# A change to a kernel

A Trainium2 kernel in Tile for eight cores. Each change is traced through the code before it is run; then its result is given, and at the end why.

## The inputs

From the reference program:

~~~python
kernel_name = 'mk_decoder_postln_d1_seqx_r8_822bce'
~~~

The reference program's inputs, by name, type and shape, before any split over the cores:

~~~text
x: bfloat16 [4, 256, 256]
ctx_1024: bfloat16 [4, 256, 128]
L0_attn_wq: bfloat16 [256, 256]
L0_attn_wk: bfloat16 [256, 64]
L0_attn_wv: bfloat16 [256, 64]
L0_attn_wo: bfloat16 [256, 256]
L0_xattn_Wq: bfloat16 [128, 128]
L0_xattn_bq: bfloat16 [128]
L0_xattn_Wk: bfloat16 [128, 128]
L0_xattn_bk: bfloat16 [128]
L0_ffn_Wr: bfloat16 [8, 256]
L0_ffn_Wg: bfloat16 [8, 176, 256]
L0_ffn_Wu: bfloat16 [8, 176, 256]
L0_ffn_Wd: bfloat16 [8, 256, 176]
L0_ffn_Wsg: bfloat16 [352, 256]
L0_ffn_Wsu: bfloat16 [352, 256]
L0_ffn_Wsd: bfloat16 [256, 352]
~~~

## The kernel

This version passes the check below.

~~~python
import numpy as np
import concourse.bass as bass
from concourse import mybir
from concourse.libnrt import (
    TRN2_NUM_CORES_PER_NODE,
    PhysicalAddress,
    get_dma_mask_from_physical,
    logical_to_physical_core_id,
)
F32 = mybir.dt.float32
BF = mybir.dt.bfloat16
FH = mybir.dt.float16
ALU = mybir.AluOpType
ACTF = mybir.ActivationFunctionType
AX = mybir.AxisListType
ALL = ("core_a", "core_b", "hbm")
PAIR = ("core_a", "core_b")
def _chip(logical, node):
    first = logical - logical % 8
    return [logical_to_physical_core_id(first + r, node, trn_type="TRN2") for r in range(8)], logical % 8
def _gather_plan():
    node = range(TRN2_NUM_CORES_PER_NODE)
    alike = [logical_to_physical_core_id(k, 0, trn_type="TRN2") for k in node] == [logical_to_physical_core_id(k, 1, trn_type="TRN2") for k in node]
    return TRN2_NUM_CORES_PER_NODE * (1 if alike else 4)
def _route(arm):
    cores, rank = _chip(arm.logical, arm.node_id_4)
    masks = [get_dma_mask_from_physical(core, cores[0]) for core in cores]
    return rank, PhysicalAddress.from_phys(cores[0]), masks[rank], sum(bin(m).count("1") for m in masks)
def input_shard_spec():
    return {
        "x": (PAIR, None, None),
        "ctx_1024": (PAIR, None, None),
        "L0_ffn_Wg": (ALL, None, None),
        "L0_ffn_Wu": (ALL, None, None),
        "L0_ffn_Wd": (ALL, None, None),
        "L0_ffn_Wsg": (ALL, None),
        "L0_ffn_Wsu": (ALL, None),
        "L0_ffn_Wsd": ("hbm", PAIR),
    }
def _constants():
    return _masks().transpose(1, 0, 2).reshape(128, 256)
def _masks():
    out = np.zeros((2, 128, 2, 64), np.float32)
    key, i = np.arange(128)[:, None], np.arange(64)[None, :]
    for h in range(2):
        out[h, :, 0] = -30000.0 * (key > 64 * h + i)
        out[h, :, 1] = -30000.0 * (128 + key > 64 * (3 - h) + i)
    return (out.view(np.uint32) >> 16).astype(np.uint16).reshape(2, 128, 128)
def kernel(tc, ins, outs):
    nc = tc.nc
    with (
        tc.sbuf_pool(name="sb", bufs=1) as sb,
        tc.psum_pool(name="ps", bufs=1) as ps,
        tc.manual_schedule(),
    ):
        _body(tc, nc, sb, ps, ins, outs[0])
def _body(tc, nc, sb, ps, ins, out):
    cst_d = nc.inline_tensor(_constants(), name="cst")
    bank = ps.tile([128, 8, 512], F32, name="bank")
    def pt(b, shape, dt=F32, n=1, at=0):
        size = int(np.prod(shape[1:]))
        v = bank[0:shape[0], b:b + n].rearrange("p b n -> p (b n)")
        if dt != F32:
            v = v.bitcast(dt)
        v = v[:, at:at + size]
        if len(shape) > 2:
            names = "abcde"[:len(shape) - 1]
            v = v.rearrange(f"p ({' '.join(names)}) -> p {' '.join(names)}", **{k: int(s) for k, s in zip(names, shape[1:])})
        return v
    mtab = sb.tile([128, 2, 128], BF, name="mtab")
    xn = sb.tile([128, 2, 256], BF, name="xn")
    wk = sb.tile([128, 2, 64], BF, name="wk")
    wq = sb.tile([128, 2, 256], BF, name="wq")
    wv = sb.tile([128, 2, 64], BF, name="wv")
    gun = sb.tile([110, 2, 2, 256], BF, name="gun")
    dn = sb.tile([128, 2, 2, 88], BF, name="dn")
    dns = sb.tile([128, 88], BF, name="dns")
    ctx = sb.tile([128, 2, 128], BF, name="ctx")
    xw = sb.tile([128, 2, 128], BF, name="xw")
    xb = sb.tile([128, 2], BF, name="xb")
    wo = sb.tile([128, 2, 256], BF, name="wo")
    wr = sb.tile([8, 256], BF, name="wr")
    nc.sync.dma_start(out=xn[:], in_=ins["x"][0].rearrange("(t p) d -> p t d", p=128))
    nc.scalar.dma_start(out=wk[:], in_=ins["L0_attn_wk"][:, :].rearrange("(c p) n -> p c n", p=128))
    nc.sync.dma_start(out=wq[:], in_=ins["L0_attn_wq"][:, :].rearrange("(c p) n -> p c n", p=128))
    nc.scalar.dma_start(out=mtab[:].rearrange("p h n -> p (h n)"), in_=cst_d[:, :].bitcast(BF))
    nc.sync.dma_start(out=ctx[:], in_=ins["ctx_1024"][0].rearrange("(t p) c -> p t c", p=128))
    nc.scalar.preload_act_table(ACTF.Exp)
    nc.sync.dma_start(out=xw[:, 0], in_=ins["L0_xattn_Wq"][:, :])
    nc.sync.dma_start(out=xw[:, 1], in_=ins["L0_xattn_Wk"][:, :])
    nc.sync.dma_start(out=wv[:], in_=ins["L0_attn_wv"][:, :].rearrange("(c p) n -> p c n", p=128))
    idb = sb.tile([128, 128], BF, name="idb")
    jk = sb.tile([128, 512], BF, name="jk")
    mhalf = sb.tile([128, 1], F32, name="mhalf")
    idh = sb.tile([128, 128], FH, name="idh")
    vaug = sb.tile([128, 2, 8, 9], BF, name="vaug")
    p0 = sb.tile([128, 8, 4, 128], BF, name="p0")
    p1 = sb.tile([128, 8, 4, 128], BF, name="p1")
    every = sb.tile([128, 8, 256], BF, name="every")
    cen = sb.tile([128, 2, 256], FH, name="cen")
    nc.gpsimd.memset(idb[:], 1.0)
    nc.gpsimd.affine_select(out=idb[:], in_=idb[:], compare_op=ALU.is_equal, fill=0.0, base=0, pattern=[[-1, 128]], channel_multiplier=1)
    for u, (we, ws) in enumerate((("L0_ffn_Wg", "L0_ffn_Wsg"), ("L0_ffn_Wu", "L0_ffn_Wsu"))):
        nc.sync.dma_start(out=gun[0:88, u], in_=ins[we][0].rearrange("(j p) d -> p j d", p=88))
        nc.gpsimd.dma_start(out=gun[88:110, u], in_=ins[ws][:, :].rearrange("(j p) d -> p j d", p=22))
    nc.gpsimd.dma_start(out=xb[:, 0:1], in_=ins["L0_xattn_bq"][:].unsqueeze(1))
    nc.gpsimd.dma_start(out=xb[:, 1:2], in_=ins["L0_xattn_bk"][:].unsqueeze(1))
    for s in range(2):
        nc.gpsimd.dma_start(out=wo[64 * s:64 * s + 64], in_=ins["L0_attn_wo"][128 * s:128 * s + 128, :].rearrange("(c p) n -> p c n", p=64))
    for c in range(2):
        nc.sync.dma_start(out=dn[:, c], in_=ins["L0_ffn_Wd"][0, c * 128:(c + 1) * 128, :].rearrange("p (j f) -> p j f", j=2))
    nc.sync.dma_start(out=dns[:], in_=ins["L0_ffn_Wsd"][:, :])
    nc.gpsimd.dma_start(out=wr[:], in_=ins["L0_ffn_Wr"][:, :])
    nc.vector.memset(jk[:], 0.0)
    nc.vector.memset(mhalf[:], -0.5)
    rmask = sb.tile([128, 4], F32, name="rmask")
    rmf = sb.tile([128, 4, 128], BF, name="rmf")
    nc.vector.tensor_reduce(rmask[:], idb[:].rearrange("p (g r d) -> p r g d", g=4, r=4), AX.XY, ALU.add)
    nc.vector.tensor_copy(rmf[:], rmask[:].unsqueeze(2).to_broadcast([128, 4, 128]))
    nc.vector.tensor_copy(idh[:], idb[:])
    nc.vector.memset(vaug[:], 1.0)
    nc.vector.memset(p1[:, :, :, 0:64], 0.0)
    nc.gpsimd.memset(cen[:], -1.0 / 256)
    pid = nc.vector.partition_id()
    half = pid % 2
    nmsk = sb.tile([128, 2, 64], BF, name="nmsk")
    def warm(dst, n, cols=512):
        for _ in range(n):
            nc.tensor.matmul(dst[:, 0:cols], lhsT=jk[:, 0:128], rhs=jk[:, 0:cols], start=True, stop=True)
    xT = sb.tile([128, 2, 256], BF, name="xT")
    xTq = sb.tile([128, 2, 128], BF, name="xTq")
    jb = pt(7, [128, 512])
    warm(jb, 4)
    xt_ps = [pt(2, [128, 256], BF), pt(3, [128, 256], BF)]
    for c in range(2):
        for t in range(2):
            nc.tensor.transpose(xt_ps[c][:, t * 128:(t + 1) * 128], xn[:, t, c * 128:(c + 1) * 128], idb[:])
    warm(jb, 1)
    wkd = sb.tile([128, 2, 8, 4, 8], BF, name="wkd")
    msk = sb.tile([128, 2, 64], BF, name="msk")
    nc.vector.tensor_copy(wkd[:].rearrange("p c g r d -> p (c g) r d"),
                          wk[:].rearrange("p c (g d) -> p (c g) d", d=8).unsqueeze(2).to_broadcast([128, 16, 4, 8]))
    nc.scalar.copy(xT[:, 0], xt_ps[0])
    nc.vector.tensor_copy(xT[:, 1], xt_ps[1])
    nc.vector.tensor_copy(xTq[:, :, 0:64], xT[:, :, bass.ds(half * 64, 64)])
    nc.vector.tensor_copy(xTq[:, :, 64:128], xT[:, :, bass.ds(192 - half * 64, 64)])
    kT = sb.tile([128, 2, 256], BF, name="kT")
    qT = sb.tile([128, 2, 128], BF, name="qT")
    qx = sb.tile([128, 2, 4, 128], BF, name="qx")
    k_ps = [pt(4, [128, 256]), pt(5, [128, 256])]
    q_ps = [pt(0, [128, 256]), pt(1, [128, 256])]
    def qproj(t):
        for c in range(2):
            nc.tensor.matmul(q_ps[t], lhsT=wq[:, c, t * 128:(t + 1) * 128], rhs=xT[:, c], start=c == 0, stop=c == 1)
    def kproj(t):
        for c in range(2):
            nc.tensor.matmul(k_ps[t], lhsT=wkd[:, c, 4 * t:4 * t + 4].rearrange("p g r d -> p (g r d)"), rhs=xT[:, c], start=c == 0, stop=c == 1)
        nc.scalar.copy(kT[:, t], k_ps[t])
    def qcopy(t):
        nc.vector.tensor_copy(qT[:, t, 0:64], q_ps[t][:, bass.ds(half * 64, 64)])
        nc.vector.tensor_copy(qT[:, t, 64:128], q_ps[t][:, bass.ds(192 - half * 64, 64)])
    def qmask(t):
        nc.vector.tensor_tensor(qx[:, t], qT[:, t:t + 1].to_broadcast([128, 4, 128]), rmf[:], ALU.mult)
    qproj(0)
    kproj(0)
    qproj(1)
    kproj(1)
    qcopy(0)
    qmask(0)
    nc.vector.tensor_copy(nmsk[:].rearrange("p s q -> p (s q)"), mtab[:, bass.ds(half, 1)].rearrange("p o n -> p (o n)"))
    qcopy(1)
    for t in range(2):
        nc.gpsimd.tensor_tensor(cen[:, t, t * 128:(t + 1) * 128], cen[:, t, t * 128:(t + 1) * 128], idh[:], ALU.add)
    nc.gpsimd.tensor_scalar(msk[:], nmsk[:], -1.0, None, ALU.is_ge)
    scale = 1.0 / np.sqrt(8.0)
    def s0(b0, ga, masked=True):
        s = pt(b0, [128, 2, 512], n=2)
        for i in range(2):
            if masked:
                nc.tensor.matmul(s[:, i].rearrange("p (r q) -> p r q", r=4)[:, :, 0:64], lhsT=idb[:], rhs=nmsk[:, 0:1].to_broadcast([128, 4, 64]),
                                 start=True, stop=False, skip_group_check=True)
        for i in range(2):
            g = ga + i
            t, b = g // 4, 32 * (g % 4)
            nc.tensor.matmul(s[:, i], lhsT=kT[b:b + 32, t, 0:128], rhs=qx[b:b + 32, t].rearrange("p r q -> p (r q)"),
                             start=not masked, stop=True, skip_group_check=masked)
        nc.scalar.activation(p0[:, ga:ga + 2].rearrange("p g r q -> p (g r q)"), s.rearrange("p g n -> p (g n)"), ACTF.Exp, scale=scale)
    def s1(b0, ga, masked=True):
        s = pt(b0, [128, 2, 512], n=2)
        for i in range(2 if masked else 0):
            nc.tensor.matmul(s[:, i], lhsT=idb[:], rhs=nmsk[:, 1:2].to_broadcast([128, 8, 64]), start=True, stop=False, skip_group_check=True)
        for i in range(2):
            for t in range(2):
                b = 32 * ((ga + i) % 4)
                nc.tensor.matmul(s[:, i, t * 256:(t + 1) * 256], lhsT=kT[b:b + 32, t, 128:256], rhs=qx[b:b + 32, t, :, 64:128],
                                 start=not masked, stop=True, skip_group_check=masked)
        return s
    def m0(ga, eng):
        dst = p0[:, ga:ga + 2, :, 0:64].rearrange("p g r q -> p (g r) q")
        eng.tensor_tensor(dst, dst, msk[:, 0:1].to_broadcast([128, 8, 64]), ALU.mult)
    def m1(ga, i, eng):
        dst = p1[:, ga + i:ga + i + 5:4, :, 64:128]
        eng.tensor_tensor(dst, dst, msk[:, 1:2].unsqueeze(1).to_broadcast([128, 2, 4, 64]), ALU.mult)
    def e1(s, ga, i):
        dst = p1[:, ga + i:ga + i + 5:4, :, 64:128]
        nc.scalar.activation(dst, s[:, i].rearrange("p (t r q) -> p t r q", t=2, r=4), ACTF.Exp, scale=scale)
    po = [pt(2, [128, 16, 9]), pt(5, [128, 16, 9])]
    begun = set()
    def pv(g, kt):
        c = (g % 4) // 2
        src = p1 if kt else p0
        for r in range(4):
            slot = ((g // 4) * 2 + g % 2) * 4 + r
            nc.tensor.matmul(po[c][:, slot, :], lhsT=src[:, g, r, :], rhs=vaug[:, kt, g, :], start=c not in begun, stop=True, skip_group_check=True)
            begun.add(c)
    y = sb.tile([128, 2, 16, 8], FH, name="y")
    rec = sb.tile([128, 2, 16], F32, name="rec")
    yT = sb.tile([128, 2, 128], FH, name="yT")
    yt_ps = [pt(2, [128, 128], FH), pt(5, [128, 128], FH)]
    def norm(c):
        nc.vector.reciprocal(rec[:, c], po[c][:, :, 8])
        nc.vector.tensor_tensor(y[:, c], po[c][:, :, 0:8], rec[:, c].unsqueeze(2).to_broadcast([128, 16, 8]), ALU.mult)
    def ytr(c):
        nc.tensor.transpose(yt_ps[c], y[:, c].rearrange("p h d -> p (h d)"), idh[:])
        nc.vector.tensor_copy(yT[:, c], yt_ps[c])
    s0(6, 0, False)
    cT = sb.tile([128, 4, 128], BF, name="cT")
    ct_ps = [pt(2, [128, 2, 128], BF), pt(3, [128, 2, 128], BF)]
    for t in range(2):
        nc.tensor.transpose(ct_ps[0][:, t], ctx[:, t], idb[:])
    for t in range(2):
        nc.tensor.transpose(ct_ps[1][:, t], xw[:, t], idb[:])
    qmask(1)
    for i in range(2):
        nc.vector.tensor_copy(cT[:, 2 * i:2 * i + 2], ct_ps[i])
    m0(0, nc.gpsimd)
    s0(0, 4)
    wmg = sb.tile([128, 880], BF, name="wmg")
    wmd = sb.tile([88, 640], BF, name="wmd")
    wag = sb.tile([128, 8, 880], BF, name="wag")
    wad = sb.tile([88, 8, 640], BF, name="wad")
    qk = sb.tile([128, 2, 256], F32, name="qk")
    qk_ps = pt(3, [128, 2, 256])
    for i in range(2):
        nc.tensor.matmul(qk_ps[:, i], lhsT=cT[:, 2 + i], rhs=cT[:, 0:2].rearrange("p t n -> p (t n)"), start=True, stop=True)
    for i in range(2):
        nc.vector.tensor_scalar(qk[:, i], qk_ps[:, i], xb[:, i:i + 1], None, ALU.add)
    woT = sb.tile([128, 512], BF, name="woT")
    wot_ps = pt(7, [128, 512], BF)
    for d in range(2):
        for c in range(2):
            nc.tensor.transpose(wot_ps[:, d * 256 + c * 128:d * 256 + (c + 1) * 128], wo[:, c, d * 128:(d + 1) * 128], idb[:])
    sC = s1(4, 0, False)
    v_ps = pt(7, [128, 2, 64], at=264)
    for t in range(2):
        for c in range(2):
            nc.tensor.matmul(v_ps[:, t], lhsT=xT[:, c, t * 128:(t + 1) * 128], rhs=wv[:, c], start=c == 0, stop=c == 1)
    gu_ps = pt(2, [128, 2, 2, 2, 110], BF)
    for c in range(2):
        for u in range(2):
            for j in range(2):
                nc.tensor.transpose(gu_ps[:, c, u, j], gun[:, u, j, c * 128:(c + 1) * 128], idb[0:110, 0:110])
    nc.vector.tensor_copy(woT[:], wot_ps)
    nc.vector.tensor_copy(vaug[:, :, :, 0:8], v_ps.rearrange("p t (g d) -> p t g d", d=8))
    e1(sC, 0, 0)
    e1(sC, 0, 1)
    nc.vector.tensor_copy(wmg[:], gu_ps.rearrange("p c u j f -> p (c u j f)"))
    s0(0, 2, False)
    nmax = sb.tile([128, 2], F32, name="nmax")
    en_ps = [pt(6, [128, 256]), pt(7, [128, 256])]
    for m in range(2):
        nc.tensor.matmul(en_ps[m], lhsT=qk[:, 0, m * 128:(m + 1) * 128], rhs=qk[:, 1], start=True, stop=True)
        nc.vector.tensor_reduce(nmax[:, m:m + 1], en_ps[m], AX.X, ALU.max, negate=True)
    ex = sb.tile([128, 2, 256], FH, name="ex")
    esum = sb.tile([128, 2], F32, name="esum")
    erec = sb.tile([128, 2], F32, name="erec")
    cenr = sb.tile([128, 2, 256], FH, name="cenr")
    for m in range(2):
        nc.scalar.activation(ex[:, m], en_ps[m], ACTF.Exp, bias=nmax[:, m:m + 1], accum_out=esum[:, m:m + 1])
    s0(4, 6, False)
    m0(2, nc.vector)
    nc.vector.reciprocal(erec[:], esum[:])
    for m in range(2):
        nc.vector.tensor_scalar(cenr[:, m], cen[:, m], erec[:, m:m + 1], None, ALU.mult)
    sF = s1(0, 2)
    e1(sF, 2, 0)
    e1(sF, 2, 1)
    d_ps = pt(3, [88, 5, 128], BF)
    for j in range(2):
        for c in range(2):
            nc.tensor.transpose(d_ps[:, 2 * j + c], dn[:, c, j], idb[:])
    nc.tensor.transpose(d_ps[:, 4], dns[:], idb[:])
    wrT = sb.tile([128, 2, 8], BF, name="wrT")
    wr_ps = pt(3, [128, 2, 8], BF, at=640)
    for c in range(2):
        nc.tensor.transpose(wr_ps[:, c], wr[:, c * 128:(c + 1) * 128], idb[0:8, 0:8])
    nc.vector.tensor_copy(wmd[:], d_ps.rearrange("p j d -> p (j d)"))
    nc.vector.tensor_copy(wrT[:], wr_ps)
    m1(0, 0, nc.gpsimd)
    with tc.collective(replica_groups=[list(range(8))], shared_outs=[wag[:], wad[:]], sems=2) as cc:
        inc = cc.remote_dma_broadcast_einops(wag[:], wmg[:], remote_sem=cc.sems[0], repeat="R p f -> S p R f")
        cc.wait_inc(cc.sems[0], inc, acquire=[wag[:]])
        m1(0, 1, nc.gpsimd)
        inc = cc.remote_dma_broadcast_einops(wad[:], wmd[:], remote_sem=cc.sems[1], repeat="R p f -> S p R f")
        cc.wait_inc(cc.sems[1], inc, acquire=[wad[:]])
    wg_all = wag[:].rearrange("p r (c u j f) -> p r c u j f", c=2, u=2, j=2)
    wd_all = wad[:, :, 0:512].rearrange("p r (j d) -> p r j d", j=2)
    nc.gpsimd.memset(every[:], 0.0)
    for g in (0, 1, 4, 5):
        pv(g, 0)
    for g in (0, 4, 1, 5):
        pv(g, 1)
    norm(0)
    m0(6, nc.vector)
    attc = sb.tile([128, 2, 256], FH, name="attc")
    at_ps = [pt(6, [128, 256]), pt(7, [128, 256])]
    for n in range(2):
        for m in range(2):
            nc.tensor.matmul(at_ps[n], lhsT=ex[:, m, n * 128:(n + 1) * 128], rhs=cenr[:, m], start=m == 0, stop=m == 1)
    for n in range(2):
        nc.vector.tensor_tensor(attc[:, n], at_ps[n], cen[:, n], ALU.add)
    for g in (2, 3, 6, 7):
        pv(g, 0)
    for g in (2, 6, 3, 7):
        pv(g, 1)
    ytr(0)
    m2 = sb.tile([128, 2, 256], FH, name="m2")
    m2_ps = [pt(4, [128, 256]), pt(0, [128, 256])]
    norm(1)
    for c in range(2):
        for d in range(2):
            nc.tensor.matmul(m2_ps[c], lhsT=woT[:, d * 256 + c * 128:d * 256 + (c + 1) * 128], rhs=attc[:, d], start=d == 0, stop=d == 1)
    nc.scalar.copy(m2[:, 0], m2_ps[0])
    nc.vector.tensor_copy(m2[:, 1], m2_ps[1])
    nc.scalar.preload_act_table(ACTF.Silu)
    r2t_ps = pt(7, [128, 2, 128])
    r1_ps = pt(6, [128, 256])
    r2_ps = pt(3, [128, 256])
    def rmm1(c):
        nc.tensor.matmul(r1_ps, lhsT=yT[:, c], rhs=wo[:, c], start=False, stop=c == 1, skip_group_check=True)
    def rmm2(c):
        nc.tensor.matmul(r2_ps, lhsT=yT[:, c], rhs=m2[:, c], start=False, stop=c == 1, skip_group_check=True)
        for m in range(2):
            nc.tensor.matmul(r2t_ps[:, m], lhsT=m2[:, c, m * 128:(m + 1) * 128], rhs=yT[:, c], start=False, stop=c == 1, skip_group_check=True)
    ytr(1)
    for c in range(2):
        nc.tensor.matmul(r1_ps[:, c * 128:(c + 1) * 128], lhsT=xTq[:, c], rhs=idb[:], start=c == 0, stop=False, skip_group_check=True)
    for c in range(2):
        nc.tensor.matmul(r2_ps, lhsT=xTq[:, c], rhs=attc[:, c], start=c == 0, stop=False, skip_group_check=True)
    for m in range(2):
        for c in range(2):
            nc.tensor.matmul(r2t_ps[:, m], lhsT=attc[:, c, m * 128:(m + 1) * 128], rhs=xTq[:, c], start=m + c == 0, stop=False, skip_group_check=True)
    for c in range(2):
        rmm1(c)
    for c in range(2):
        rmm2(c)
    x2T = sb.tile([128, 2, 128], FH, name="x2T")
    sq = sb.tile([128, 256], BF, name="sq")
    var2 = sb.tile([128, 1], F32, name="var2")
    st = sb.tile([128, 6], F32, name="st")
    mv = sb.tile([128, 2], F32, name="mv")
    e1v = sb.tile([128, 1], F32, name="e1v")
    v2 = sb.tile([128, 1], F32, name="v2")
    e3 = sb.tile([128, 1], F32, name="e3")
    rstd = sb.tile([128, 1], F32, name="rstd")
    nc.vector.bn_stats(st[:], r1_ps)
    nc.scalar.activation(sq[:], r2_ps, ACTF.Square, scale=1.0 / 16, accum_out=var2[:])
    nc.scalar.copy(x2T[:], r2t_ps)
    nc.vector.bn_aggr(mv[:], st[:])
    nc.vector.tensor_scalar(e1v[:], mv[:, 1:2], 1e-5, 1e-5, ALU.add, ALU.mult)
    nc.vector.tensor_scalar(v2[:], var2[:], e1v[:], None, ALU.add)
    nc.gpsimd.tensor_tensor(rstd[:], v2[:], mhalf[:], ALU.pow)
    sg = sb.tile([128, 10, 176], BF, name="sg")
    hh = sb.tile([128, 10, 176], BF, name="hh")
    hs = hh[:, 8:10].rearrange("p s f -> p (s f)")
    wts = sb.tile([128, 8], F32, name="wts")
    dg = sb.tile([128, 4, 128], FH, name="dg")
    hT = sb.tile([88, 8, 2, 128], BF, name="hT")
    hsT = sb.tile([88, 4, 128], BF, name="hsT")
    dn_ps = r2_ps
    def gate(s, e):
        if e < 8:
            for c in range(2):
                nc.tensor.matmul(s[:, 0:352], lhsT=x2T[:, c], rhs=wg_all[:, e, c, :, :, 0:88], start=c == 0, stop=c == 1)
        else:
            for u in range(2):
                for c in range(2):
                    nc.tensor.matmul(s[:, 176 * u:176 * u + 176], lhsT=x2T[:, c], rhs=wg_all[:, 4 * (e - 8):4 * (e - 8) + 4, c, u, :, 88:110],
                                     start=c == 0, stop=c == 1)
    def gates(b, e):
        s = pt(b, [128, 2, 512], n=2)
        for i in range(2):
            gate(s[:, i], e + i)
        return s
    def silu(s, e):
        nc.scalar.activation(sg[:, e:e + 2], s[:, :, 0:176], ACTF.Silu, scale=rstd[:])
    def glu(s, e):
        nc.vector.tensor_tensor(hh[:, e:e + 2], sg[:, e:e + 2], s[:, :, 176:352], ALU.mult)
    def gluw(s, e):
        nc.vector.scalar_tensor_tensor(hh[:, e], sg[:, e], wts[:, e:e + 1], s[:, e % 2, 176:352], ALU.mult, ALU.mult)
    def tr(b, r0):
        t = pt(b, [88, 4, 128])
        for i in range(2):
            for j in range(2):
                nc.tensor.matmul(t[:, 2 * i + j], lhsT=hh[:, r0 + i, j * 88:(j + 1) * 88], rhs=dg[:, r0 + i] if r0 < 4 else idb[:], start=True, stop=True)
        return t
    def cp(t, r0, eng):
        eng(hT[:, r0:r0 + 2].rearrange("p r j q -> p (r j) q"), t)
    def down(r0):
        for i in range(2):
            for j in range(2):
                nc.tensor.matmul(dn_ps, lhsT=hT[:, r0 + i, j], rhs=wd_all[:, r0 + i, j], start=False,
                                 stop=(r0 + i == 7 and j == 1), skip_group_check=True)
    lg_ps = pt(2, [128, 8])
    for c in range(2):
        nc.tensor.matmul(lg_ps, lhsT=x2T[:, c], rhs=wrT[:, c], start=c == 0, stop=c == 1)
    s89 = gates(0, 8)
    s01 = gates(4, 0)
    s23 = gates(6, 2)
    top = sb.tile([128, 8], F32, name="top")
    dif = sb.tile([128, 8], F32, name="dif")
    sel = sb.tile([128, 8], F32, name="sel")
    th = sb.tile([128, 8], F32, name="th")
    den = sb.tile([128, 8], F32, name="den")
    ee = sb.tile([128, 8], F32, name="ee")
    ssum = sb.tile([128, 1], F32, name="ssum")
    nc.vector.max(top[:], lg_ps)
    nc.vector.tensor_scalar(dif[:], lg_ps, top[:, 0:1], 0.5, ALU.subtract, ALU.mult)
    nc.vector.tensor_scalar(sel[:], lg_ps, top[:, 1:2], None, ALU.is_ge)
    nc.vector.tensor_scalar(e3[:], v2[:], 1e-5, None, ALU.mult)
    nc.scalar.activation(th[:], dif[:], ACTF.Tanh, scale=rstd[:])
    silu(s89, 8)
    silu(s01, 0)
    silu(s23, 2)
    nc.vector.tensor_scalar(den[:], th[:], -1.0, 1.0, ALU.mult, ALU.add)
    nc.vector.reciprocal(den[:], den[:])
    nc.vector.scalar_tensor_tensor(ee[:], th[:], 1.0, den[:], ALU.add, ALU.mult, accum_out=ssum[:])
    glu(s89, 8)
    nc.vector.reciprocal(ssum[:], ssum[:])
    glu(s01, 0)
    nc.vector.scalar_tensor_tensor(wts[:], ee[:], ssum[:], sel[:], ALU.mult, ALU.mult)
    glu(s23, 2)
    for e in range(4):
        nc.vector.tensor_scalar(dg[:, e], idh[:], wts[:, e:e + 1], None, ALU.mult)
    hs_ps = pt(2, [88, 4, 128])
    for f in range(4):
        nc.tensor.matmul(hs_ps[:, f], lhsT=hs[:, 88 * f:88 * f + 88], rhs=idb[:], start=True, stop=True)
    s45 = gates(0, 4)
    s67 = gates(4, 6)
    silu(s45, 4)
    nc.scalar.copy(hsT[:], hs_ps)
    silu(s67, 6)
    t01 = tr(6, 0)
    t23 = tr(7, 2)
    for e in (4, 5):
        gluw(s45, e)
    for f in range(4):
        nc.tensor.matmul(dn_ps, lhsT=hsT[:, f], rhs=wad[:, 2 * f:2 * f + 2, 512:640], start=False, stop=False, skip_group_check=True)
    cp(t01, 0, nc.scalar.copy)
    for e in (6, 7):
        gluw(s67, e)
    t45 = tr(2, 4)
    down(0)
    cp(t23, 2, nc.vector.tensor_copy)
    cp(t45, 4, nc.scalar.copy)
    t67 = tr(0, 6)
    down(2)
    down(4)
    nc.vector.tensor_copy(hT[:, 6], t67[:, 0:2])
    nc.scalar.copy(hT[:, 7], t67[:, 2:4])
    down(6)
    st3 = sb.tile([128, 6], F32, name="st3")
    mv3 = sb.tile([128, 2], F32, name="mv3")
    std3 = sb.tile([128, 1], F32, name="std3")
    rs3 = sb.tile([128, 1], F32, name="rs3")
    ctr = sb.tile([128, 256], FH, name="ctr")
    res = sb.tile([128, 256], BF, name="res")
    nc.scalar.preload_act_table(ACTF.Sqrt)
    nc.vector.bn_stats(st3[:], dn_ps)
    nc.vector.bn_aggr(mv3[:], st3[:])
    nc.scalar.activation(std3[:], mv3[:, 1:2], ACTF.Sqrt, bias=e3[:])
    nc.vector.tensor_scalar(ctr[:], dn_ps, mv3[:, 0:1], None, ALU.subtract)
    nc.vector.reciprocal(rs3[:], std3[:])
    nc.vector.tensor_scalar(res[:], ctr[:], rs3[:], None, ALU.mult)
    arms = _gather_plan()
    with tc.collective(replica_groups=[list(range(8))], shared_outs=[every[:]], sems=1) as cc:
        (recv,) = cc.sems
        for arm in tc.SwitchCoreId([mybir.EngineType.Pool], n=arms):
            rank, dst, mask, total = _route(arm)
            cc.remote_dma(every[:, rank], res[:], remote_sem=recv, pid=dst.pnc, routing_id=dst.rid, dma_engine_mask=mask)
            if rank == 0:
                cc.wait_inc(recv, total, acquire=[every[:]])
    ev = every[:].rearrange("p (b h) d -> p b h d", h=2)
    ob = out[:, :, :].rearrange("b (k p) d -> p b k d", p=64)
    nc.sync.dma_start(out=out[:, 64:192, :].rearrange("b p d -> p b d"), in_=ev[:, :, 1])
    nc.scalar.dma_start(out=ob[:, :, 0], in_=ev[0:64, :, 0])
    nc.sync.dma_start(out=ob[:, :, 3], in_=ev[64:128, :, 0])
~~~

## The check

Each version is built for the chip and then run in the instruction-level simulator with its race detector on. The run must end, and the outputs must be finite and agree with the reference within bounds. A version can fail by a data race, a semaphore race, a deadlock, NaN or inf, wrong values, a read of memory that it has not written, or a refusal by the build. The simulator fills memory that was never written with NaN and refuses most reads of bytes that still belong to an earlier tile. Tile gives a tile its slot at its first write; tiles of one tag take their slots in the order in which the code first writes them, while other ready work may be reordered; a deadlock over slots is found when the kernel is built. The race detector takes semaphore waits and drains, with what follows from them, as order. Queue order serves between TensorE's matmuls and transposes, except in the row-tile case below; on another engine it does not order a compute instruction's write after an earlier compute instruction's read, whatever the distance. It also counts as data races, when nothing orders them, two engines on one PSUM bank and 32-partition quadrant, reads included; two matmuls from different row tiles of one tiling mode into one bank and quadrant; and two Pool instructions in which different Q7 cores both read or both write the same 16 partitions, the cores being counted from each operand's start partition. A wait on an engine's compute instruction covers its earlier compute instructions. Most reads of SBUF or PSUM bytes last written under another tensor's name are refused, padding included.

## Change 1, to the kernel above

~~~diff
--- before.py
+++ after.py
@@ -77,7 +77,7 @@
     dns = sb.tile([128, 88], BF, name="dns")
     ctx = sb.tile([128, 2, 128], BF, name="ctx")
     xw = sb.tile([128, 2, 128], BF, name="xw")
-    xb = sb.tile([128, 2], BF, name="xb")
+    xb = sb.tile([128, 1], BF, name="xb")
     wo = sb.tile([128, 2, 256], BF, name="wo")
     wr = sb.tile([8, 256], BF, name="wr")
     nc.sync.dma_start(out=xn[:], in_=ins["x"][0].rearrange("(t p) d -> p t d", p=128))
@@ -103,8 +103,7 @@
     for u, (we, ws) in enumerate((("L0_ffn_Wg", "L0_ffn_Wsg"), ("L0_ffn_Wu", "L0_ffn_Wsu"))):
         nc.sync.dma_start(out=gun[0:88, u], in_=ins[we][0].rearrange("(j p) d -> p j d", p=88))
         nc.gpsimd.dma_start(out=gun[88:110, u], in_=ins[ws][:, :].rearrange("(j p) d -> p j d", p=22))
-    nc.gpsimd.dma_start(out=xb[:, 0:1], in_=ins["L0_xattn_bq"][:].unsqueeze(1))
-    nc.gpsimd.dma_start(out=xb[:, 1:2], in_=ins["L0_xattn_bk"][:].unsqueeze(1))
+    nc.gpsimd.dma_start(out=xb[:], in_=ins["L0_xattn_bq"][:].unsqueeze(1))
     for s in range(2):
         nc.gpsimd.dma_start(out=wo[64 * s:64 * s + 64], in_=ins["L0_attn_wo"][128 * s:128 * s + 128, :].rearrange("(c p) n -> p c n", p=64))
     for c in range(2):
@@ -224,52 +223,60 @@
         nc.tensor.transpose(yt_ps[c], y[:, c].rearrange("p h d -> p (h d)"), idh[:])
         nc.vector.tensor_copy(yT[:, c], yt_ps[c])
     s0(6, 0, False)
-    cT = sb.tile([128, 4, 128], BF, name="cT")
-    ct_ps = [pt(2, [128, 2, 128], BF), pt(3, [128, 2, 128], BF)]
+    cT = sb.tile([128, 256], BF, name="cT")
+    gT = sb.tile([128, 2, 128], BF, name="gT")
+    g0 = sb.tile([128, 1], F32, name="g0")
+    tq = sb.tile([128, 2, 256], BF, name="tq")
+    ct_ps = pt(2, [128, 256], BF)
+    g_ps = pt(3, [128, 128])
+    g0_ps = pt(3, [128, 1], at=128)
+    t_ps = pt(3, [128, 256], at=256)
     for t in range(2):
-        nc.tensor.transpose(ct_ps[0][:, t], ctx[:, t], idb[:])
-    for t in range(2):
-        nc.tensor.transpose(ct_ps[1][:, t], xw[:, t], idb[:])
+        nc.tensor.transpose(ct_ps[:, t * 128:(t + 1) * 128], ctx[:, t], idb[:])
+    s0(0, 4)
+    nc.tensor.matmul(g_ps, lhsT=xw[:, 0], rhs=xw[:, 1], start=True, stop=True)
+    nc.tensor.matmul(g0_ps, lhsT=xw[:, 1], rhs=xb[:], start=True, stop=True)
     qmask(1)
-    for i in range(2):
-        nc.vector.tensor_copy(cT[:, 2 * i:2 * i + 2], ct_ps[i])
+    nc.vector.tensor_copy(cT[:], ct_ps)
+    nc.vector.tensor_copy(gT[:, 0], g_ps)
+    nc.vector.tensor_tensor(gT[:, 1], g_ps, gT[:, 0], ALU.subtract)
+    nc.vector.tensor_copy(g0[:], g0_ps)
     m0(0, nc.gpsimd)
-    s0(0, 4)
     wmg = sb.tile([128, 880], BF, name="wmg")
     wmd = sb.tile([88, 640], BF, name="wmd")
     wag = sb.tile([128, 8, 880], BF, name="wag")
     wad = sb.tile([88, 8, 640], BF, name="wad")
-    qk = sb.tile([128, 2, 256], F32, name="qk")
-    qk_ps = pt(3, [128, 2, 256])
+    woT = sb.tile([128, 512], BF, name="woT")
+    gu_ps = pt(2, [128, 2, 2, 2, 110], BF)
+    for c in range(2):
+        for u in range(2):
+            for j in range(2):
+                nc.tensor.transpose(gu_ps[:, c, u, j], gun[:, u, j, c * 128:(c + 1) * 128], idb[0:110, 0:110])
     for i in range(2):
-        nc.tensor.matmul(qk_ps[:, i], lhsT=cT[:, 2 + i], rhs=cT[:, 0:2].rearrange("p t n -> p (t n)"), start=True, stop=True)
-    for i in range(2):
-        nc.vector.tensor_scalar(qk[:, i], qk_ps[:, i], xb[:, i:i + 1], None, ALU.add)
-    woT = sb.tile([128, 512], BF, name="woT")
+        nc.tensor.matmul(t_ps, lhsT=gT[:, i], rhs=cT[:], start=i == 0, stop=i == 1)
+    nc.vector.tensor_scalar(tq[:, 0], t_ps, g0[:], None, ALU.add)
+    nc.vector.scalar_tensor_tensor(tq[:, 1], t_ps, g0[:], tq[:, 0], ALU.add, ALU.subtract)
+    sC = s1(4, 0, False)
+    e1(sC, 0, 0)
+    e1(sC, 0, 1)
+    m1(0, 0, nc.gpsimd)
+    nc.vector.tensor_copy(wmg[:], gu_ps.rearrange("p c u j f -> p (c u j f)"))
     wot_ps = pt(7, [128, 512], BF)
     for d in range(2):
         for c in range(2):
             nc.tensor.transpose(wot_ps[:, d * 256 + c * 128:d * 256 + (c + 1) * 128], wo[:, c, d * 128:(d + 1) * 128], idb[:])
-    sC = s1(4, 0, False)
     v_ps = pt(7, [128, 2, 64], at=264)
     for t in range(2):
         for c in range(2):
             nc.tensor.matmul(v_ps[:, t], lhsT=xT[:, c, t * 128:(t + 1) * 128], rhs=wv[:, c], start=c == 0, stop=c == 1)
-    gu_ps = pt(2, [128, 2, 2, 2, 110], BF)
-    for c in range(2):
-        for u in range(2):
-            for j in range(2):
-                nc.tensor.transpose(gu_ps[:, c, u, j], gun[:, u, j, c * 128:(c + 1) * 128], idb[0:110, 0:110])
-    nc.vector.tensor_copy(woT[:], wot_ps)
     nc.vector.tensor_copy(vaug[:, :, :, 0:8], v_ps.rearrange("p t (g d) -> p t g d", d=8))
-    e1(sC, 0, 0)
-    e1(sC, 0, 1)
-    nc.vector.tensor_copy(wmg[:], gu_ps.rearrange("p c u j f -> p (c u j f)"))
     s0(0, 2, False)
     nmax = sb.tile([128, 2], F32, name="nmax")
-    en_ps = [pt(6, [128, 256]), pt(7, [128, 256])]
+    en_ps = [pt(6, [128, 256]), pt(6, [128, 256], at=256)]
     for m in range(2):
-        nc.tensor.matmul(en_ps[m], lhsT=qk[:, 0, m * 128:(m + 1) * 128], rhs=qk[:, 1], start=True, stop=True)
+        for i in range(2):
+            nc.tensor.matmul(en_ps[m], lhsT=tq[:, i, m * 128:(m + 1) * 128], rhs=cT[:], start=i == 0, stop=i == 1)
+    for m in range(2):
         nc.vector.tensor_reduce(nmax[:, m:m + 1], en_ps[m], AX.X, ALU.max, negate=True)
     ex = sb.tile([128, 2, 256], FH, name="ex")
     esum = sb.tile([128, 2], F32, name="esum")
@@ -278,13 +285,10 @@
     for m in range(2):
         nc.scalar.activation(ex[:, m], en_ps[m], ACTF.Exp, bias=nmax[:, m:m + 1], accum_out=esum[:, m:m + 1])
     s0(4, 6, False)
+    nc.vector.tensor_copy(woT[:], wot_ps)
     m0(2, nc.vector)
-    nc.vector.reciprocal(erec[:], esum[:])
-    for m in range(2):
-        nc.vector.tensor_scalar(cenr[:, m], cen[:, m], erec[:, m:m + 1], None, ALU.mult)
-    sF = s1(0, 2)
-    e1(sF, 2, 0)
-    e1(sF, 2, 1)
+    for g in (0, 1, 4, 5):
+        pv(g, 0)
     d_ps = pt(3, [88, 5, 128], BF)
     for j in range(2):
         for c in range(2):
@@ -296,7 +300,6 @@
         nc.tensor.transpose(wr_ps[:, c], wr[:, c * 128:(c + 1) * 128], idb[0:8, 0:8])
     nc.vector.tensor_copy(wmd[:], d_ps.rearrange("p j d -> p (j d)"))
     nc.vector.tensor_copy(wrT[:], wr_ps)
-    m1(0, 0, nc.gpsimd)
     with tc.collective(replica_groups=[list(range(8))], shared_outs=[wag[:], wad[:]], sems=2) as cc:
         inc = cc.remote_dma_broadcast_einops(wag[:], wmg[:], remote_sem=cc.sems[0], repeat="R p f -> S p R f")
         cc.wait_inc(cc.sems[0], inc, acquire=[wag[:]])
@@ -306,20 +309,26 @@
     wg_all = wag[:].rearrange("p r (c u j f) -> p r c u j f", c=2, u=2, j=2)
     wd_all = wad[:, :, 0:512].rearrange("p r (j d) -> p r j d", j=2)
     nc.gpsimd.memset(every[:], 0.0)
-    for g in (0, 1, 4, 5):
-        pv(g, 0)
+    sF = s1(0, 2)
+    e1(sF, 2, 0)
+    e1(sF, 2, 1)
+    nc.vector.reciprocal(erec[:], esum[:])
+    for m in range(2):
+        nc.vector.tensor_scalar(cenr[:, m], cen[:, m], erec[:, m:m + 1], None, ALU.mult)
     for g in (0, 4, 1, 5):
         pv(g, 1)
-    norm(0)
-    m0(6, nc.vector)
+    for g in (2, 3):
+        pv(g, 0)
     attc = sb.tile([128, 2, 256], FH, name="attc")
     at_ps = [pt(6, [128, 256]), pt(7, [128, 256])]
     for n in range(2):
         for m in range(2):
             nc.tensor.matmul(at_ps[n], lhsT=ex[:, m, n * 128:(n + 1) * 128], rhs=cenr[:, m], start=m == 0, stop=m == 1)
+    norm(0)
+    m0(6, nc.vector)
     for n in range(2):
         nc.vector.tensor_tensor(attc[:, n], at_ps[n], cen[:, n], ALU.add)
-    for g in (2, 3, 6, 7):
+    for g in (6, 7):
         pv(g, 0)
     for g in (2, 6, 3, 7):
         pv(g, 1)
~~~

### Trace

1. Hunks in order.
 - `xb` shrinks to [128, 1]; one DMA of `L0_xattn_bq` remains and the `bk` load goes.
 - The block after `s0(6, 0, False)`: `cT` becomes [128, 256]; new `gT`, `g0`, `tq` (SBUF); `ct_ps` in bank 2; `g_ps`, `g0_ps`, `t_ps` in bank 3; `s0(0, 4)` moves up, before `qmask(1)`.
 - `qk` goes; the `gu_ps` transposes (bank 2) move earlier; `m1(0, 0, ...)` moves earlier; `wot_ps` and `v_ps` stay in bank 7, now later.
 - `en_ps` takes both halves of bank 6, each with two matmuls.
 - The `woT` copy moves after `s0(4, 6, False)`; `pv(g, 0)` for 0, 1, 4, 5 moves before `d_ps`; `sF`, `erec`, `cenr` move after the collective.
 - `norm(0)` and `m0(6, ...)` move after the `at_ps` matmuls; `pv` for g 2, 3 is split from 6, 7.

2. The algebra. Before, `qk` held Wq·ctxᵀ + bq and Wk·ctxᵀ + bk, and energy row m was their product. In a softmax over n, the terms with bk·(Wq c_m + bq) do not depend on n and cancel. What remains is (Wkᵀ Wq c_m + Wkᵀ bq)·c_n. `g_ps` is `xw[:, 0]`ᵀ · `xw[:, 1]` = Wqᵀ Wk, so `lhsT=gT` gives Wkᵀ Wq c. `g0_ps` is `lhsT=xw[:, 1], rhs=xb[:]` = Wkᵀ bq. Both match, so dropping bk is legitimate.

3. Is the bf16 split sound? `gT[:, 0]` is the rounded value and `gT[:, 1]` the remainder, both accumulated into `t_ps`. `tq[:, 1]` is (t + g0) − `tq[:, 0]`. The two `en_ps` matmuls per m add the high and low parts. About 16 bits of mantissa survive, and `cT` was bf16 already. No accuracy suspicion stands.

4. Operand legality. `tensor_tensor(gT[:, 1], g_ps, gT[:, 0], ...)` has one PSUM input, and so has the `scalar_tensor_tensor`, whose scalar `g0` is in SBUF. The Trainium skill's PSUM page permits VectorE at most one PSUM tensor input, and that is kept. `t_ps` covers fp32 columns 256 to 511, `g_ps` 0 to 127, `g0_ps` column 128: all inside bank 3.

5. Do the several `start=True` writes in bank 3 damage one another? The PSUM page states that `first_mm` clears bits over the whole bank, not data. `g_ps` and `g0_ps` are single matmuls, complete before `t_ps` opens; the `t_ps` pair has no other start between its two matmuls. In bank 6, the pair for m = 0 closes before the start for m = 1, and data stays. Bank sharing between PE and VectorE lies inside the one tensor `bank`, where same-bank pairs on two engines are serialized. Closed.

6. Moved accesses, each with its reads: for every one, who wrote the bytes first? Begin with `s0(0, 4)`. Its loop has ga = 4, so i = 0 gives g = 4, t = 1, b = 0; i = 1 gives g = 5, t = 1, b = 32. The score matmul is `lhsT=kT[b:b + 32, t, 0:128], rhs=qx[b:b + 32, t]`, hence it reads `kT[0:32, 1]`, `kT[32:64, 1]`, `qx[0:32, 1]` and `qx[32:64, 1]`. `kT[:, 1]` is written by `kproj(1)`, earlier. The mask operand `nmsk` is written before too.

7. Who writes `qx[:, 1]`? Only `qmask(t)` writes `qx`: `nc.vector.tensor_tensor(qx[:, t], ...)`. `qmask(0)` is called after `qcopy(0)` and fills `qx[:, 0]`. `qmask(1)` is called once, in the changed block. The new sequence there is: the two `ctx` transposes, `s0(0, 4)`, the `g_ps` matmul, the `g0_ps` matmul, then `qmask(1)`. In the old text `qmask(1)` preceded `s0(0, 4)`, with the `cT` copies and `m0(0, nc.gpsimd)` between. So in code order the read of `qx[:, 1]` now comes ahead of its only write.

8. Could a dependency still put the write first? Dependencies follow the order in which instructions are traced. At the trace of the `s0(0, 4)` matmul there is no earlier writer of `qx[:, 1]` to wait on; the later `qmask(1)` instead becomes a write after a read, and waits for the matmuls. The tile itself already has its slot, from `qmask(0)`, so no slot error arises; only those bytes are bare. Its storage is a `bufs=1` tile with a name of its own, used by nothing else, so the bytes are never written before the read. The order is fixed this way on any schedule that honours the dependencies.

9. What follows from the read? The simulator holds NaN in those bytes. The masked variant first writes the mask with `start=True`, then accumulates the score: 32 rows of NaN enter every output of groups 4 and 5. `Exp` would write NaN into `p0[:, 4:6]`, and `pv(4, 0)` and `pv(5, 0)` would carry it into `po[0]`. The access that fails is the matmul's read itself, before any of this spread.

10. Remaining places, briefly. `s1(4, 0, False)` reads `qx[:, t, :, 64:128]` for both t, but stands after `qmask(1)`. `gu_ps` overwrites bank 2 after the `cT` copy is traced. `pv` on c = 0 starts bank 2 after the `wmg` copy. `pv(2, 0)` starts bank 5 after `s0(4, 6, False)` has been read by its `Exp`. `woT` is copied before `at_ps[1]` takes bank 7, and before the `m2_ps` matmuls. `wot_ps` ends at fp32 column 255, below `v_ps` at 264. `m0(6, ...)` precedes `pv(6, 0)`. `cenr` is written before the `at_ps` matmuls. None adds a fault.

11. Weighing. One fault is certain: `s0(0, 4)` reads `qx[:, 1]` before `qmask(1)`, the sole writer. Nothing in steps 2 to 5 or 10 is met sooner. The forecast is a read of never-written memory; its other possible face would be the NaN that this read propagates.

Verdict before the run: it reads memory that it has not written, or goes out of bounds (chance of passing: 3 in 100).

### Result

The version read memory that it had not written, or went out of bounds.

~~~text
concourse.bass_interp.WorkerFailure: Worker process crashed during simulation: 1 (exit code 1), 2 (exit code 1), 3 (exit code 1), 4 (exit code 1), 5 (exit code 1), 6 (exit code 1), 7 (exit code 1), 8 (exit code 1)
Worker 1 raised RuntimeError: Attempt to read data for sbuf tensor qx_180 (id: 37) accessed memory that's uninitialized
(The other workers' errors are in this exception's `raised`, and on stderr.)
~~~

## Trying a fix

Step 7 found this fault. The message's sbuf tensor `qx_180` is the tile `qx`, and its uninitialized data are `qx[:, 1]`, read by the score matmuls of `s0(0, 4)`. The repair must put `qmask(1)` before that call; its own inputs are already written there.

~~~diff
--- before.py
+++ after.py
@@ -234,8 +234,8 @@
     for t in range(2):
         nc.tensor.transpose(ct_ps[:, t * 128:(t + 1) * 128], ctx[:, t], idb[:])
+    qmask(1)
     s0(0, 4)
     nc.tensor.matmul(g_ps, lhsT=xw[:, 0], rhs=xw[:, 1], start=True, stop=True)
     nc.tensor.matmul(g0_ps, lhsT=xw[:, 1], rhs=xb[:], start=True, stop=True)
-    qmask(1)
     nc.vector.tensor_copy(cT[:], ct_ps)
     nc.vector.tensor_copy(gT[:, 0], g_ps)
~~~

With `qmask(1)` traced first, the matmuls of groups 4 and 5 depend on its write. It reads only `qT[:, 1]` and `rmf`, both written earlier, so no wait cycle arises, and no space or count changes. The remaining risk is a fault that the early stop hid: the rounding of the split energies, or an order among the moved uses of banks 2, 3, 6 and 7. Those were recounted without a finding, so a pass is likely. Chance of passing: 90 in 100.

The patched version passed the check.

The run confirms that, with `qmask(1)` traced before `s0(0, 4)`, the patched version meets no further fault that the check can see; it was not run on a chip. The patch cures the fault and keeps the rest of the change. It gives up issuing the score matmuls of groups 4 and 5 without waiting for `qmask(1)`, a wait that their data require. The moved hunks passed together; no run tested one alone.

## Why change 1 failed

The rule that decides is the check's: bytes must be written before they are read. The place of the writer comes from the code. In the first kernel `s0(0, 4)` stood after `qmask(1)`, and that order alone protected its read of `qx[:, 1]`.

By the code a chip would be harmed too: the scores of groups 4 and 5 would be formed from whatever SBUF held there.

The trace in hindsight. Steps 6 to 8 decided it, and they hold.

The patched version settles the doubts of steps 2 to 5 and 10, bank sharing and accuracy included, for the simulator alone and for the moved lines together. Step 9's spread of NaN was not run, since the read stopped first.

To carry over. When a call to a helper such as `s0` is moved up, work out which slice its arguments select and check that the call which writes that slice still comes before it.
